# A change to a kernel

A Trainium2 kernel in raw Bass. Each change is traced through the code before it is run; then its result is given, and at the end why.

## The inputs

From the reference program:

~~~python
kernel_name = 'mk_gnn_resnorm_d1_gnn_r8_718a2d'
~~~

The reference program's inputs, by name, type and shape:

~~~text
x: float32 [6250, 64]
src: int32 [206250]
dst: int32 [206250]
edge_attr_64: float32 [206250, 64]
L0_gnn_Wq: float32 [3, 64, 64]
L0_gnn_bq: float32 [3, 64]
L0_gnn_Wk: float32 [3, 64, 64]
L0_gnn_bk: float32 [3, 64]
L0_gnn_Wv: float32 [3, 64, 64]
L0_gnn_bv: float32 [3, 64]
L0_gnn_We: float32 [3, 64, 64]
L0_gnn_Ws: float32 [3, 64, 64]
L0_gnn_bs: float32 [3, 64]
L0_gnn_ln_gamma: float32 [2, 64]
L0_gnn_ln_beta: float32 [2, 64]
~~~

## The kernel

This version passes the check below. Parts that the changes do not touch are left out, as marked.

~~~python
from contextlib import ExitStack
import concourse.bass as bass
from concourse import mybir
F32 = mybir.dt.float32
BF16 = mybir.dt.bfloat16
I32 = mybir.dt.int32
ALU = mybir.AluOpType
ACT = mybir.ActivationFunctionType
AX = mybir.AxisListType
N, E, D, L = 6250, 206250, 64, 3
P = 128
T = 13
EC = T * P
SLOTS = 4
GROUPS = -(-E // (EC * SLOTS))
C = GROUPS * SLOTS
W = 64
NWIN = -(-N // W)
U0B = 4
U0N = -(-(N + W) // (U0B * P))
NP = U0N * U0B * P
PAD_DST = 1 << 20
F2 = 2 * D
UC = F2 + 1
FP = 3 * D
UW = UC + D
SC = UC + 1
UPITCH = 160
BIG = 3.0e38
M_INIT = -1.5e38
LN_EPS = 1e-5
FORCE_GENERAL = 0
def gnn_kernel(nc, x, xT, src, dst, edge, w_qT, w_ke, w_sk, w_ve, w_vec, out, x_table, u_table):
    with ExitStack() as ctx:
        def sb(name, shape, dt=F32):
            return ctx.enter_context(nc.sbuf_tensor(name, shape, dt))
        def ps(name, shape, dt=F32):
            return ctx.enter_context(nc.psum_tensor(name, shape, dt))
        def sem(name):
            return ctx.enter_context(nc.semaphore(name))
        dst_i = sb("dst_i", [P, (C + 1) * T], I32)
# ... lines 42 to 73 left out
        u_win = [sb(f"u_win{s}", [P, UW]) for s in range(SLOTS)]
        x0 = [sb(f"x0{s}", [W, D]) for s in range(SLOTS)]
# ... lines 76 to 115 left out
        shift = sb("shift", [W, 1])
        big = sb("big", [P, max(U0N * U0B * UW, NWIN * SC)])
        u0_out = big[:, 0:U0N * U0B * UW].rearrange("p (b f) -> p b f", f=UW)
        all_flat = big[0:W, 0:NWIN * SC]
        all_state = all_flat.rearrange("p (w f) -> p w f", f=SC)
        u_ps = ps("u_ps", [P, 6, 512])
        neT_ps = u_ps[:, 5, :].bitcast(BF16).rearrange("p (j e) -> p j e", e=P)
        max_ps = ps("max_ps", [P, 512])
        agg_ps = ps("agg_ps", [P, 512])
        cmT = max_ps[0:W, 0:P]
        m_bc = max_ps[:, P:P + W]
# ... lines 127 to 132 left out
        def u_slot(t):
            return u_ps[:, t // 3, (t % 3) * UPITCH:(t % 3) * UPITCH + UC]
# ... lines 135 to 150 left out
        u0_copied = sem("u0_copied")
        x_stored = sem("x_stored")
        u_stored = sem("u_stored")
        out_stored = sem("out_stored")
        layer_stored = sem("layer_stored")
        layer_w = sem("layer_w")
        edge_loaded = [sem(f"edge_loaded{s}") for s in range(SLOTS)]
        rows_loaded = [sem(f"rows_loaded{s}") for s in range(SLOTS)]
        uwin_loaded = [sem(f"uwin_loaded{s}") for s in range(SLOTS)]
        x0_loaded = [sem(f"x0_loaded{s}") for s in range(SLOTS)]
        idx_ready = sem("idx_ready")
        rel_ready = sem("rel_ready")
# ... lines 163 to 186 left out
        sums_copied = sem("sums_copied")
        merged = sem("merged")
        aggT_done = sem("aggT_done")
        aggT_ready = sem("aggT_ready")
        dpos_ready = sem("dpos_ready")
        dinv_ready = sem("dinv_ready")
        some_ready = sem("some_ready")
        skip_ready = sem("skip_ready")
        o_done = sem("o_done")
        xo_ready = sem("xo_ready")
# ... lines 197 to 201 left out
        xn_ready = sem("xn_ready")
        xnew_ready = sem("xnew_ready")
        xnT_done = sem("xnT_done")
        xnT_ready = sem("xnT_ready")
        uo_done = sem("uo_done")
        uo_ready = sem("uo_ready")
        mx_ready = sem("mx_ready")
        mneg_ready = sem("mneg_ready")
        ex_ready = sem("ex_ready")
        lse_ready = sem("lse_ready")
        shift_ready = sem("shift_ready")
        logp_ready = sem("logp_ready")
        res_bns = sem("res_bns")
        res_mv = sem("res_mv")
        res_lnv = sem("res_lnv")
        res_rstd = sem("res_rstd")
        res_ready = sem("res_ready")
        sp_mark = sem("sp_mark")
        pool_mark = sem("pool_mark")
        pe_mark = sem("pe_mark")
        dve_mark = sem("dve_mark")
        win_free = sem("win_free")
        win_landed = sem("win_landed")
        win_loaded = sem("win_loaded")
        rows_stored = sem("rows_stored")
        rows_kept = sem("rows_kept")
        window_merged = sem("window_merged")
        state_set = sem("state_set")
        state_got = sem("state_got")
        N_WEIGHTS = 6
        STEPS = C * NWIN + NWIN
        block = ctx.enter_context(nc.Block())
        def rows(table, row):
            return table[bass.ds(row, W), :]
        @block.sync
        def _(sp):
            sp.dma_start(src_l[:, 0:C * T], src).then_inc(src_loaded, 16)
            sp.dma_start(dst_i[:], dst).then_inc(dst_loaded, 16)
            sp.dma_start(qT_sb[:], w_qT).then_inc(weights_loaded, 16)
            sp.dma_start(ke_sb[:], w_ke).then_inc(weights_loaded, 16)
            sp.dma_start(g_all[:, :, UC:UW], w_sk).then_inc(weights_loaded, 16)
            sp.dma_start(xT1[0:D, :], xT).then_inc(weights_loaded, 16)
            sp.dma_start(ve_all[:], w_ve).then_inc(weights_loaded, 16)
            sp.dma_start(vec_all[:], w_vec).then_inc(weights_loaded, 16)
            def load_edges(c, s):
                e = edge[bass.ds(c, 1), :, :].rearrange("a p (t d) -> (a p) t d", d=D)
                sp.dma_start(feat[s][:, :, D:F2], e).then_inc(edge_loaded[s], 16)
            def load(l, c, s, last):
                node = sp.value_load(dst_i[0:1, bass.ds(c * T, 1)], min_val=0, max_val=N - 1)
                load_edges(c, s)
                for h in range(2):
                    sp.dma_start(u_win[s][h * W:(h + 1) * W, :], rows(u_table, l * NP + node)).then_inc(uwin_loaded[s], 16)
                if last:
                    sp.dma_start(x0[s][:], rows(x, node)).then_inc(x0_loaded[s], 16)
            def store(l, c, s, last):
                node = sp.value_load(dst_i[0:1, bass.ds(c * T, 1)], min_val=0, max_val=N - 1)
                if last:
                    c1 = sp.snap(c + 1)
                    sp.wait_ge(res_ready, c1)
                    sp.dma_start(rows(out, node), xnew[s][:]).then_inc(out_stored, 16)
                    sp.wait_ge(out_stored, 16 * c1)
                else:
                    n = sp.snap(l * C + c)
                    x_row = sp.snap(l * NP + node)
                    u_row = sp.snap((l + 1) * NP + node)
                    sp.wait_ge(uo_ready, n + 1)
                    sp.dma_start(rows(x_table, x_row), xnew[s][:]).then_inc(x_stored, 16)
                    sp.dma_start(rows(u_table, u_row), u_out[s][:]).then_inc(u_stored, 16)
                    sp.wait_ge(x_stored, 16 * (n + 1))
                    sp.wait_ge(u_stored, 16 * (n + 1 + U0N))
                sp.sem_inc(sp_mark, 1)
            def sorted_layer(l, last):
                for s in range(SLOTS):
                    load(l, s, s, last)
                with sp.Fori(1, GROUPS) as g:
                    for s in range(SLOTS):
                        store(l, (g - 1) * SLOTS + s, s, last)
                        load(l, g * SLOTS + s, s, last)
                for s in range(SLOTS):
                    store(l, C - SLOTS + s, s, last)
                sp.sem_inc(layer_stored, 1)
            def load_window(row, j):
                sp.wait_ge(win_free, j + 1)
                sp.sem_inc(sp_mark, 1)
                for h in range(2):
                    sp.dma_start(u_win[0][h * W:(h + 1) * W, :], rows(u_table, row)).then_inc(win_landed, 16)
                sp.wait_ge(win_landed, 32)
                sp.sem_clear(win_landed)
                sp.sem_inc(win_loaded, 1)
            def general_layer(l, last):
                with sp.Fori(0, GROUPS) as g:
                    for s in range(SLOTS):
                        c = sp.snap(g * SLOTS + s)
                        load_edges(c, s)
                        with sp.Fori(0, NWIN) as w:
                            load_window(l * NP + w * W, l * STEPS + c * NWIN + w)
                with sp.Fori(0, NWIN) as w:
                    n = sp.snap(l * NWIN + w)
                    row = sp.snap(w * W)
                    if last:
                        sp.dma_start(x0[0][:], rows(x, row)).then_inc(rows_stored, 16)
                        sp.wait_ge(rows_stored, 16)
                        sp.sem_clear(rows_stored)
                    load_window(l * NP + row, l * STEPS + C * NWIN + w)
                    if last:
                        sp.wait_ge(res_ready, w + 1)
                        sp.dma_start(rows(out, row), xnew[0][:]).then_inc(rows_stored, 16)
                        sp.wait_ge(rows_stored, 16)
                    else:
                        x_row = sp.snap(l * NP + row)
                        u_row = sp.snap((l + 1) * NP + row)
                        sp.wait_ge(uo_ready, n + 1)
                        sp.dma_start(rows(x_table, x_row), xnew[0][:]).then_inc(rows_stored, 16)
                        sp.dma_start(rows(u_table, u_row), u_out[0][:]).then_inc(rows_stored, 16)
                        sp.wait_ge(rows_stored, 32)
                    sp.sem_clear(rows_stored)
                    sp.sem_inc(rows_kept, 1)
                sp.sem_inc(layer_stored, 1)
            for i in range(U0N):
                sp.wait_ge(u0_copied, i + 1)
                r = u_table[i * U0B * P:(i + 1) * U0B * P, :].rearrange("(b p) f -> p b f", p=P)
                sp.dma_start(r, u0_out[:, i * U0B:(i + 1) * U0B, :]).then_inc(u_stored, 16)
            for l in range(L - 1):
                sp.dma_start(x_table[l * NP:(l + 1) * NP, :], x).then_inc(x_filled, 16)
            sp.wait_ge(u_stored, 16 * U0N)
            sp.wait_ge(x_filled, 16 * (L - 1))
            sp.wait_ge(flag_ready, 1)
            general = sp.value_load(flag_i[:], min_val=0, max_val=1)
            with sp.If(general):
                with sp.Fori(0, L - 1) as l:
                    general_layer(l, False)
                general_layer(L - 1, True)
            with sp.Else():
                with sp.Fori(0, L - 1) as l:
                    sorted_layer(l, False)
                sorted_layer(L - 1, True)
                sp.wait_ge(out_stored, 16 * C)
                sp.wait_ge(x_stored, 16 * (L - 1) * C)
                sp.wait_ge(u_stored, 16 * ((L - 1) * C + U0N))
        @block.gpsimd
        def _(pool):
            nc.gpsimd.iota(iota_i[:], pattern=[[1, P]], base=0, channel_multiplier=0).then_inc(iota_ready, 1)
            nc.gpsimd.iota(diag_i[:], pattern=[[1, P]], base=0, channel_multiplier=-1).then_inc(iota_ready, 1)
            def gather(table, n1, s):
                pool.wait_ge(idx_ready, n1)
                pool.sem_inc(pool_mark, 1)
                for t in range(T):
                    nc.gpsimd.indirect_dma_start(
                        feat[s][:, t, 0:D], None, table, bass.IndirectOffsetOnAxis(idx[s][:, t:t + 1], 0),
                    ).then_inc(rows_loaded[s], 16)
            def layer(table, l):
                for s in range(SLOTS):
                    gather(table, l * C + s + 1, s)
                with pool.Fori(1, GROUPS) as g:
                    for s in range(SLOTS):
                        n1 = pool.snap((l * C + s + 1) + g * SLOTS)
                        pool.wait_ge(merged, n1 - SLOTS)
                        gather(table, n1, s)
            layer(x, 0)
# ... lines 361 to 364 left out
        def _(act):
            nc.scalar.preload_act_table_set("natural_log_exp_and_others")
            for l in range(L):
                act.wait_ge(g_mm, l + 1)
                act.wait_ge(weights_loaded, 16 * N_WEIGHTS)
                nc.scalar.activation(g_all[:, l, 0:UC], u_ps[0:D + 1, l, 0:UC], ACT.Copy, scale=D ** -0.5).then_inc(g_ready, 1)
            for i in range(U0N):
                act.wait_ge(u0_mm, i + 1)
                for h in range(2):
# ... lines 374 to 376 left out
            def mask_rows(n1):
                act.wait_ge(neT_done, n1)
                for half in (slice(0, W), slice(W, P)):
                    nc.scalar.activation(mT_by[half, 0, 0:(T + 1) // 2, :], neT_ps[0:W, 0:(T + 1) // 2, :], ACT.Copy,
                                         scale=-1.0, bias=1.0)
                    ins = nc.scalar.activation(mT_by[half, 1, 0:T // 2, :], neT_ps[W:P, 0:T // 2, :], ACT.Copy,
                                               scale=-1.0, bias=1.0)
                ins.then_inc(mT_ready, 1)
            def u_high(s):
                nc.scalar.copy(u_parts[:, 0:UC], u_win[s][:, 0:UC]).then_inc(high_ready, 1)
            def u_middle(n1):
                act.wait_ge(rest_ready, n1)
                nc.scalar.copy(u_parts[W:P, 0:UC], u_rest[W:P, :])
                nc.scalar.copy(u_mid[:], u_rest[0:W, :]).then_inc(mid_ready, 1)
            def copy_sums(k, n1):
                act.wait_ge(agg_done, n1)
                nc.scalar.copy(state[k][0:W, 0:UC], agg).then_inc(sums_copied, 1)
            def factor(m, n1):
                act.wait_ge(mdif_ready, n1)
                nc.scalar.activation(m_fac[0:m, :], m_dif[0:m, :], ACT.Exp).then_inc(mfac_ready, 1)
            def exponentials(n1):
                act.wait_ge(shifted, n1)
                nc.scalar.activation(prob[:], score[:], ACT.Exp).then_inc(prob_ready, 1)
            def copy_aggT(n1):
                act.wait_ge(aggT_done, n1)
                nc.scalar.copy(aggT[:], aggT_ps).then_inc(aggT_ready, 1)
            def inverse_std(n1, mv_done, ln_done, done):
                act.wait_ge(mv_done, n1)
                nc.scalar.activation(lnv[:], mv[:, 1:2], ACT.Ln, bias=eps_t[0:W, :]).then_inc(ln_done, 1)
                act.wait_ge(ln_done, n1)
                nc.scalar.activation(rstd[:], lnv[:], ACT.Exp, scale=-0.5).then_inc(done, 1)
            def node_std(n1, c1, last):
                if last:
                    act.wait_ge(mneg_ready, c1)
                    nc.scalar.activation(ex[:], xr[:], ACT.Exp, bias=mneg[:], accum_out=esum[:]).then_inc(ex_ready, 1)
                    act.wait_ge(ex_ready, c1)
                    nc.scalar.activation(lse[:], esum[:], ACT.Ln).then_inc(lse_ready, 1)
                    inverse_std(c1, res_mv, res_lnv, res_rstd)
                else:
                    inverse_std(n1, mv_ready, lnv_ready, rstd_ready)
            def node_copies(s, n1, last):
                if not last:
                    act.wait_ge(xnT_done, n1)
                    nc.scalar.copy(xnT[0:D, :], xnT_ps).then_inc(xnT_ready, 1)
                    act.wait_ge(uo_done, n1)
                    nc.scalar.copy(u_out[s][:], uo_ps).then_inc(uo_ready, 1)
            def layer_weights(l, last):
                nc.scalar.copy(ve_cur[:], ve_all[:, bass.ds(l, 1), :].rearrange("p a d -> p (a d)"))
                ins = nc.scalar.copy(vec_cur[:], vec_all[:, bass.ds(l, 1), :].rearrange("p a d -> p (a d)"))
                if not last:
                    ins = nc.scalar.copy(g_next[:], g_all[:, bass.ds(l + 1, 1), :].rearrange("p a d -> p (a d)"))
                ins.then_inc(layer_w, 1)
            def chunk(l, c, g1, s, last, before, more2):
                n = act.snap(l * C + c)
                n1 = act.snap(n + 1)
                if before:
                    copy_sums(1 - s % 2, n)
                act.wait_ge(old_done, n1)
                nc.scalar.copy(old[:], old_ps).then_inc(old_ready, 1)
                if before:
                    copy_aggT(n)
                factor(1, n1)
                exponentials(n1)
                if more2:
                    act.wait_ge(uwin_loaded[(s + 2) % SLOTS], 32 * (g1 + 1 if s >= SLOTS - 2 else g1))
                    act.wait_ge(u_gathered, n + 2)
                    u_high((s + 2) % SLOTS)
                if before:
                    node_std(n, c, last)
                if more2:
                    mask_rows(n + 3)
                    u_middle(n + 3)
                if before:
                    node_copies((s - 1) % SLOTS, n, last)
            def sorted_layer(l, last):
                layer_weights(l, last)
                act.wait_ge(uwin_loaded[0], 32 * (l * GROUPS + 1))
                u_high(0)
                u_middle(l * C + 1)
                mask_rows(l * C + 1)
                act.wait_ge(uwin_loaded[1], 32 * (l * GROUPS + 1))
                act.wait_ge(u_gathered, l * C + 1)
                u_high(1)
                u_middle(l * C + 2)
                mask_rows(l * C + 2)
                for s in range(SLOTS):
                    chunk(l, s, l * GROUPS + 1, s, last, s > 0, True)
                with act.Fori(1, GROUPS - 1) as g:
                    g1 = act.snap(l * GROUPS + g + 1)
                    for s in range(SLOTS):
                        chunk(l, g * SLOTS + s, g1, s, last, True, True)
                for s in range(SLOTS):
                    chunk(l, C - SLOTS + s, l * GROUPS + GROUPS, s, last, True, s < SLOTS - 2)
                n = act.snap(l * C + C)
                copy_sums(1, n)
                copy_aggT(n)
                node_std(n, C, last)
                node_copies(SLOTS - 1, n, last)
            def general_layer(l, last):
                layer_weights(l, last)
                with act.Fori(0, C * NWIN) as j:
                    n1 = act.snap(l * (C * NWIN) + j + 1)
                    act.wait_ge(win_loaded, l * STEPS + j + 1)
                    u_high(0)
                    u_middle(n1)
                    mask_rows(n1)
                    factor(W, n1)
                    exponentials(n1)
                    copy_sums(0, n1)
                with act.Fori(0, NWIN) as w:
                    n1 = act.snap(l * NWIN + w + 1)
                    copy_aggT(n1)
                    node_std(n1, w + 1, last)
                    node_copies(0, n1, last)
            act.wait_ge(flag_ready, 1)
            general = act.value_load(flag_i[:], min_val=0, max_val=1)
            with act.If(general):
                with act.Fori(0, L - 1) as l:
                    general_layer(l, False)
                general_layer(L - 1, True)
            with act.Else():
                with act.Fori(0, L - 1) as l:
                    sorted_layer(l, False)
                sorted_layer(L - 1, True)
        @block.vector
        def _(dve):
# ... lines 503 to 516 left out
            for l in range(1, L):
                nc.vector.tensor_scalar(src_l[:, l * C * T:(l + 1) * C * T], src_l[:, 0:C * T], float((l - 1) * NP), None, ALU.add)
            nc.vector.tensor_copy(src_l[:, L * C * T:], src_l[:, 0:SLOTS * T])
            dve.wait_ge(dst_loaded, 16)
            nc.vector.tensor_copy(dst_f[:], dst_i[:]).then_inc(dst_ready, 1)
            dve.wait_ge(iota_ready, 2)
            nc.vector.tensor_copy(iota_n[:], iota_i[:])
            nc.vector.tensor_scalar(wbase[:], iota_i[:, 0:NWIN], float(W), None, ALU.mult)
            nc.vector.tensor_scalar(row_id[:], diag_i[:, 0:1], -1.0, None, ALU.mult)
            nc.vector.tensor_scalar(ident[:], diag_i[:], 0.0, None, ALU.is_equal)
            nc.vector.tensor_scalar(ident_b[:], diag_i[:], 0.0, None, ALU.is_equal).then_inc(const_ready, 1)
            dve.wait_ge(const_ready, 2)
            dve.wait_ge(base_mm, 1)
# ... lines 530 to 533 left out
            dve.wait_ge(test_step, 1)
            nc.vector.tensor_scalar(sel_all[:], step_b[0:W + 1, :], row_id[0:W + 1, :], None, ALU.is_equal)
            nc.vector.memset(lim[:, C - 1:C], float(W - 1))
            nc.vector.tensor_scalar(lim[:, 0:C - 1], step_b[:, 1:C], float(W - 1), None, ALU.min).then_inc(test_step, 1)
            full = dst_f[:, 0:C * T].rearrange("p (c t) -> p c t", t=T)
            nc.vector.tensor_tensor(far[:], full, base_b[:, 0:C].unsqueeze(2).to_broadcast([P, C, T]),
# ... lines 540 to 547 left out
            nc.vector.tensor_reduce(bad[:, 0:1], wide[:], AX.XY, ALU.add)
            nc.vector.tensor_scalar(lim[:], step_b[:], float(W), None, ALU.is_gt).then_inc(test_step, 1)
            nc.vector.tensor_scalar(bad[:, 2:3], base_b[:, 0:1], 0.0, float(FORCE_GENERAL), ALU.is_gt, ALU.add)
            nc.vector.tensor_scalar(bad[:, 3:4], base_b[:, C - 1:C], float(N - W), None, ALU.is_lt)
            dve.wait_ge(test_step, 7)
            nc.vector.tensor_reduce(bad[:, 1:2], lim[:], AX.X, ALU.add).then_inc(test_step, 1)
            dve.wait_ge(test_step, 8)
            nc.vector.tensor_reduce(bad_n[:], bad[:], AX.X, ALU.add).then_inc(bad_ready, 1)
            dve.wait_ge(bad_mm, 1)
            nc.vector.tensor_scalar(flag_f[:], max_ps[0:1, 256:257], 1.0, None, ALU.min).then_inc(test_step, 1)
            dve.wait_ge(test_step, 9)
            nc.vector.tensor_copy(flag_i[:], flag_f[:]).then_inc(flag_ready, 1)
            def node_mask(c, base, k, n1):
                nc.vector.tensor_scalar(rel[:], dst_f[:, bass.ds(c * T, T)], base, None, ALU.subtract).then_inc(rel_ready, 1)
                dve.wait_ge(rel_ready, n1)
                nc.vector.tensor_tensor(ne[k][:], rel[:].unsqueeze(2).to_broadcast([P, T, W]),
                                        iota_n[:, 0:W].unsqueeze(1).to_broadcast([P, T, W]), ALU.not_equal).then_inc(ne_ready, 1)
            def u_remainder(s, n1):
                dve.wait_ge(high_ready, n1)
                nc.vector.tensor_tensor(u_rest[:], u_win[s][:, 0:UC], u_parts[:, 0:UC], ALU.subtract).then_inc(rest_ready, 1)
            def u_last(n1):
                dve.wait_ge(mid_ready, n1)
                nc.vector.tensor_tensor(u_parts[0:W, UC:2 * UC], u_rest[0:W, :], u_mid[:], ALU.subtract).then_inc(parts_ready, 1)
            def scores(s, g1, n1):
                dve.wait_ge(u_gathered, n1)
                dve.wait_ge(edge_loaded[s], 16 * g1)
                dve.wait_ge(rows_loaded[s], (16 * T) * g1)
                for t in range(T):
                    ins = nc.vector.tensor_tensor_reduce(dot_out[:, t, :], feat[s][:, t, 0:UC], u_slot(t), 1.0, 0.0,
                                                         ALU.mult, ALU.add, alpha[:, t:t + 1])
                ins.then_inc(dots_done, 1)
            def maxima(k, n1):
                dve.wait_ge(dots_done, n1)
                nc.vector.scalar_tensor_tensor(score[:], ne[k][:], -BIG, alpha[:].unsqueeze(2).to_broadcast([P, T, W]),
                                               ALU.mult, ALU.add).then_inc(score_ready, 1)
                dve.wait_ge(score_ready, n1)
                nc.vector.tensor_reduce(cmax[:], score[:].rearrange("p t n -> p n t"), AX.X, ALU.max).then_inc(cmax_ready, 1)
            def subtract_max(n1):
                dve.wait_ge(m_bc_done, n1)
                nc.vector.tensor_tensor(score[:], score[:], m_bc.unsqueeze(1).to_broadcast([P, T, W]),
                                        ALU.subtract).then_inc(shifted, 1)
            def node_inverse(k, s, n1):
                nc.vector.tensor_scalar(d_pos[:], state[k][0:W, F2:UC], 1e-30, None, ALU.max).then_inc(dpos_ready, 1)
                dve.wait_ge(dpos_ready, n1)
                nc.vector.reciprocal(d_inv[:], d_pos[:]).then_inc(dinv_ready, 1)
                dve.wait_ge(dinv_ready, n1)
                nc.vector.tensor_tensor(some[:], state[k][0:W, F2:UC], d_inv[:], ALU.mult).then_inc(some_ready, 1)
                dve.wait_ge(some_ready, n1)
                nc.vector.scalar_tensor_tensor(skip[:], vec_cur[:, 0:D], some[:], u_win[s][0:W, UC:UW], ALU.mult,
                                               ALU.add).then_inc(skip_ready, 1)
            def node_out(n1, c1, last):
                dve.wait_ge(o_done, n1)
                dve.wait_ge(skip_ready, n1)
                nc.vector.scalar_tensor_tensor(xo[:], o_ps, d_inv[:], skip[:], ALU.mult, ALU.add).then_inc(xo_ready, 1)
                dve.wait_ge(xo_ready, n1)
                nc.vector.tensor_scalar(xr[:], xo[:], 0.0, None, ALU.max).then_inc(xr_ready, 1)
                dve.wait_ge(xr_ready, n1)
                if last:
                    nc.vector.tensor_reduce(mx[:], xr[:], AX.X, ALU.max).then_inc(mx_ready, 1)
                    dve.wait_ge(mx_ready, c1)
                    nc.vector.tensor_scalar(mneg[:], mx[:], -1.0, None, ALU.mult).then_inc(mneg_ready, 1)
                else:
                    nc.vector.bn_stats(bns[:], xr[:]).then_inc(bns_ready, 1)
                    dve.wait_ge(bns_ready, n1)
                    dve.sem_inc(dve_mark, 1)
                    nc.vector.bn_aggr(mv[:], bns[:]).then_inc(mv_ready, 1)
            def node_norm(s, n1, c1, last, x0_here=None):
                if last:
                    dve.wait_ge(lse_ready, c1)
                    nc.vector.tensor_tensor(shift[:], mx[:], lse[:], ALU.add).then_inc(shift_ready, 1)
                    if x0_here is not None:
                        dve.wait_ge(x0_loaded[s], x0_here)
                    dve.wait_ge(shift_ready, c1)
                    nc.vector.scalar_tensor_tensor(xn[:], xr[:], shift[:], x0[s][:], ALU.subtract,
                                                   ALU.add).then_inc(logp_ready, 1)
                    dve.wait_ge(logp_ready, c1)
                    nc.vector.bn_stats(bns[:], xn[:]).then_inc(res_bns, 1)
                    dve.wait_ge(res_bns, c1)
                    dve.sem_inc(dve_mark, 1)
                    nc.vector.bn_aggr(mv[:], bns[:]).then_inc(res_mv, 1)
                    dve.wait_ge(res_rstd, c1)
                    nc.vector.tensor_scalar(xnew[s][:], xn[:], mv[:, 0:1], rstd[:], ALU.subtract, ALU.mult).then_inc(res_ready, 1)
                else:
                    dve.wait_ge(mv_ready, n1)
                    nc.vector.scalar_tensor_tensor(xn[:], xr[:], mv[:, 0:1], vec_cur[:, D:2 * D], ALU.subtract,
                                                   ALU.mult).then_inc(xn_ready, 1)
                    dve.wait_ge(rstd_ready, n1)
                    dve.wait_ge(xn_ready, n1)
                    nc.vector.scalar_tensor_tensor(xnew[s][:], xn[:], rstd[:], vec_cur[:, 2 * D:3 * D], ALU.mult,
                                                   ALU.add).then_inc(xnew_ready, 1)
            def merge(k, n1):
                dve.wait_ge(sums_copied, n1)
                dve.wait_ge(mfac_ready, n1)
                nc.vector.scalar_tensor_tensor(state[k][0:1, 0:UC], old[:, 0:UC], m_fac[0:1, :], state[k][0:1, 0:UC],
                                               ALU.mult, ALU.add).then_inc(merged, 1)
            def chunk(l, c, g1, s, last, before, more, more2):
                n = dve.snap(l * C + c)
                n1 = dve.snap(n + 1)
                k = s % 2
                ps = (s - 1) % SLOTS
                scores(s, g1, n1)
                if more:
                    u_last(n + 2)
                nc.vector.tensor_copy(idx[s][:], src_l[:, bass.ds((n + SLOTS) * T, T)]).then_inc(idx_ready, 1)
                if before:
                    dve.wait_ge(prob_ready, n)
                maxima(k, n1)
                if before:
                    merge(1 - k, n)
                nc.vector.tensor_copy(sel[:], sel_all[:, bass.ds(c, 1)]).then_inc(sel_ready, 1)
                dve.wait_ge(cmT_done, n1)
                nc.vector.tensor_reduce(cm[:], cmT, AX.X, ALU.max).then_inc(cm_ready, 1)
                if before:
                    dve.wait_ge(merged, n)
                    node_inverse(1 - k, ps, n)
                dve.wait_ge(cm_ready, n1)
                dve.wait_ge(old_ready, n1)
                nc.vector.tensor_tensor(cm[0:1, :], cm[0:1, :], old[:, UC:SC], ALU.max).then_inc(m_ready, 1)
                dve.wait_ge(m_ready, n1)
                nc.vector.tensor_scalar(diag[:], ident[0:W, 0:W], cm[:], M_INIT, ALU.mult, ALU.max).then_inc(diag_ready, 1)
                nc.vector.tensor_tensor(m_dif[0:1, :], old[:, UC:SC], cm[0:1, :], ALU.subtract).then_inc(mdif_ready, 1)
                nc.vector.tensor_scalar(state[k][0:W, UC:SC], cm[:], M_INIT, None, ALU.max)
                subtract_max(n1)
                if before:
                    node_out(n, c, last)
                if more2:
                    node_mask(c + 2, base_b[:, bass.ds(c + 2, 1)], k, n + 3)
                    u_remainder((s + 2) % SLOTS, n + 3)
                if before:
                    node_norm(ps, n, c, last, 16 * (g1 - (L - 1) * GROUPS - (s == 0)) if last else None)
            def sorted_layer(l, last):
                n0 = dve.snap(l * C)
                dve.wait_ge(layer_w, l + 1)
                node_mask(0, base_b[:, 0:1], 0, n0 + 1)
                u_remainder(0, n0 + 1)
                u_last(n0 + 1)
                node_mask(1, base_b[:, 1:2], 1, n0 + 2)
                u_remainder(1, n0 + 2)
                for s in range(SLOTS):
                    chunk(l, s, l * GROUPS + 1, s, last, s > 0, True, True)
                with dve.Fori(1, GROUPS - 1) as g:
                    g1 = dve.snap(l * GROUPS + g + 1)
                    for s in range(SLOTS):
                        chunk(l, g * SLOTS + s, g1, s, last, True, True, True)
                for s in range(SLOTS):
                    chunk(l, C - SLOTS + s, l * GROUPS + GROUPS, s, last, True, s < SLOTS - 1, s < SLOTS - 2)
                n = dve.snap(l * C + C)
                merge(1, n)
                dve.wait_ge(merged, n)
                node_inverse(1, SLOTS - 1, n)
                node_out(n, C, last)
                node_norm(SLOTS - 1, n, C, last, 16 * GROUPS if last else None)
            def general_step(l, c, g1, s, w):
                n1 = dve.snap(l * (C * NWIN) + c * NWIN + w + 1)
                m_old = all_flat[:, bass.ds(w * SC + UC, 1)]
                sums = all_flat[:, bass.ds(w * SC, UC)]
                node_mask(c, wbase[:, bass.ds(w, 1)], 0, n1)
                u_remainder(0, n1)
                u_last(n1)
                scores(s, g1, n1)
                maxima(0, n1)
                dve.wait_ge(cmT_done, n1)
                nc.vector.tensor_reduce(cm[:], cmT, AX.X, ALU.max).then_inc(cm_ready, 1)
                dve.wait_ge(cm_ready, n1)
                nc.vector.tensor_tensor(m_new[:], cm[:], m_old, ALU.max).then_inc(m_ready, 1)
                dve.wait_ge(m_ready, n1)
                nc.vector.tensor_scalar(diag[:], ident[0:W, 0:W], m_new[:], None, ALU.mult).then_inc(diag_ready, 1)
                nc.vector.tensor_tensor(m_dif[:], m_old, m_new[:], ALU.subtract).then_inc(mdif_ready, 1)
                subtract_max(n1)
                dve.wait_ge(sums_copied, n1)
                dve.wait_ge(mfac_ready, n1)
                nc.vector.scalar_tensor_tensor(sums, sums, m_fac[:], state[0][0:W, 0:UC], ALU.mult, ALU.add)
                nc.vector.tensor_copy(m_old, m_new[:]).then_inc(window_merged, 1)
                dve.wait_ge(window_merged, n1)
            def general_layer(l, last):
                dve.wait_ge(layer_w, l + 1)
                nc.vector.memset(all_flat, 0.0).then_inc(state_set, 1)
                dve.wait_ge(state_set, 2 * l + 1)
                nc.vector.memset(all_state[:, :, UC:SC], M_INIT).then_inc(state_set, 1)
                dve.wait_ge(state_set, 2 * l + 2)
                dve.sem_inc(dve_mark, 1)
                with dve.Fori(0, GROUPS) as g:
                    g1 = dve.snap(l * GROUPS + g + 1)
                    for s in range(SLOTS):
                        c = dve.snap(g * SLOTS + s)
                        with dve.Fori(0, NWIN) as w:
                            general_step(l, c, g1, s, w)
                        nc.vector.memset(m_dif[:], 0.0).then_inc(merged, 1)
                        dve.wait_ge(merged, l * C + c + 1)
                        nxt = dve.snap((l * C + c + SLOTS) * T)
                        nc.vector.tensor_copy(idx[s][:], src_l[:, bass.ds(nxt, T)]).then_inc(idx_ready, 1)
                with dve.Fori(0, NWIN) as w:
                    n1 = dve.snap(l * NWIN + w + 1)
                    nc.vector.tensor_copy(state[0][0:W, :], all_flat[:, bass.ds(w * SC, SC)]).then_inc(state_got, 1)
                    dve.wait_ge(state_got, n1)
                    dve.wait_ge(win_loaded, l * STEPS + C * NWIN + w + 1)
                    node_inverse(0, 0, n1)
                    node_out(n1, w + 1, last)
                    node_norm(0, n1, w + 1, last)
                    dve.wait_ge(rows_kept, n1)
            dve.wait_ge(flag_ready, 1)
            general = dve.value_load(flag_i[:], min_val=0, max_val=1)
            with dve.If(general):
                dve.wait_ge(u_stored, 16 * U0N)
                with dve.Fori(0, L - 1) as l:
                    general_layer(l, False)
                general_layer(L - 1, True)
            with dve.Else():
                with dve.Fori(0, L - 1) as l:
                    sorted_layer(l, False)
                sorted_layer(L - 1, True)
        @block.tensor
        def _(pe):
            pe.sem_inc(win_free, 1)
            pe.wait_ge(const_ready, 1)
            pe.wait_ge(dst_ready, 1)
            firsts = dst_f[0:1, :].rearrange("p (c t) -> p c t", t=T)[:, :, 0]
            nc.tensor.matmul(max_ps[:, 0:C + 1], ones[0:1, :], firsts, start=True, stop=True).then_inc(base_mm, 1)
            pe.wait_ge(weights_loaded, 16 * N_WEIGHTS)
            for l in range(L):
                nc.tensor.matmul(u_ps[0:D + 1, l, 0:UC], qT_sb[:, l, :], ke_sb[:, l, :], start=True, stop=True).then_inc(g_mm, 1)
            pe.wait_ge(g_ready, L)
            for i in range(U0N):
                if i >= 2:
                    pe.wait_ge(u0_copied, i - 1)
                for b in range(U0B):
                    r = (i * U0B + b) * P
                    ins = nc.tensor.matmul(u_ps[:, 2 * (i % 2) + b // 2, (b % 2) * 256:(b % 2) * 256 + UW], xT1[:, r:r + P],
                                           g_all[:, 0, :], start=True, stop=True)
                ins.then_inc(u0_mm, 1)
            pe.wait_ge(bad_ready, 1)
            pe.wait_ge(base_ready, 1)
            nc.tensor.matmul(max_ps[0:1, 256:257], bad_n[:], ones[:, 0:1], start=True, stop=True).then_inc(bad_mm, 1)
            def turn_mask(k, n1):
                pe.wait_ge(ne_ready, n1)
                for t in range(0, T, 2):
                    w = min(2, T - t) * W
                    ins = nc.tensor.transpose(neT_ps[0:w, t // 2, :], ne[k][:, t:t + w // W, :].rearrange("p t n -> p (t n)"),
                                              ident_b[:])
                ins.then_inc(neT_done, 1)
            def gather_u(n1):
                pe.wait_ge(mT_ready, n1)
                pe.wait_ge(parts_ready, n1)
                for t in range(T):
                    nc.tensor.matmul(u_slot(t), mT[:, t, :], u_parts[:, 0:UC], start=True, stop=False)
                    ins = nc.tensor.matmul(u_slot(t), mT[:, t, :], u_parts[:, UC:2 * UC], start=False, stop=True)
                ins.then_inc(u_gathered, 1)
            def turn_max(n1):
                pe.wait_ge(cmax_ready, n1)
                pe.sem_inc(pe_mark, 1)
                nc.tensor.transpose(cmT, cmax[:], ident[:]).then_inc(cmT_done, 1)
            def spread_max(n1):
                pe.wait_ge(diag_ready, n1)
                nc.tensor.matmul(m_bc, ones[0:W, :], diag[:], start=True, stop=True).then_inc(m_bc_done, 1)
            def sums(s, n1):
                pe.wait_ge(prob_ready, n1)
                for t in range(T):
                    ins = nc.tensor.matmul(agg, prob[:, t, :], feat[s][:, t, 0:UC], start=(t == 0), stop=(t == T - 1))
                ins.then_inc(agg_done, 1)
            def turn_sums(k):
                nc.tensor.transpose(aggT_ps, state[k][0:W, 0:F2], ident[0:W, 0:W]).then_inc(aggT_done, 1)
            def node_product(n1):
                pe.wait_ge(aggT_ready, n1)
                nc.tensor.matmul(o_ps, aggT[:], ve_cur[:], start=True, stop=True).then_inc(o_done, 1)
            def node_rows(s, n1):
                pe.wait_ge(xnew_ready, n1)
                pe.sem_inc(pe_mark, 1)
                nc.tensor.transpose(xnT_ps, xnew[s][:], ident[0:W, 0:W]).then_inc(xnT_done, 1)
                pe.wait_ge(xnT_ready, n1)
                nc.tensor.matmul(uo_ps, xnT[:], g_next[:], start=True, stop=True).then_inc(uo_done, 1)
            def chunk(l, c, s, last, before, more, more2):
                n = pe.snap(l * C + c)
                n1 = pe.snap(n + 1)
                k = s % 2
                turn_max(n1)
                if before:
                    pe.wait_ge(merged, n)
                    pe.sem_inc(pe_mark, 1)
                    turn_sums(1 - k)
                pe.wait_ge(sel_ready, n1)
                pe.sem_inc(pe_mark, 1)
                nc.tensor.matmul(old_ps, sel[:], state[1 - k][:], start=True, stop=True).then_inc(old_done, 1)
                spread_max(n1)
                if before:
                    node_product(n)
                if more:
                    gather_u(n + 2)
                if more2:
                    turn_mask(k, n + 3)
                if before:
                    pe.wait_ge(xo_ready, n)
                    pe.sem_inc(pe_mark, 1)
                sums(s, n1)
                if before and not last:
                    node_rows((s - 1) % SLOTS, n)
                    pe.wait_ge(uo_ready, n)
                    pe.sem_inc(pe_mark, 1)
            def sorted_layer(l, last):
                pe.wait_ge(layer_w, l + 1)
                turn_mask(0, l * C + 1)
                gather_u(l * C + 1)
                turn_mask(1, l * C + 2)
                for s in range(SLOTS):
                    chunk(l, s, s, last, s > 0, True, True)
                with pe.Fori(1, GROUPS - 1) as g:
                    for s in range(SLOTS):
                        chunk(l, g * SLOTS + s, s, last, True, True, True)
                for s in range(SLOTS):
                    chunk(l, C - SLOTS + s, s, last, True, s < SLOTS - 1, s < SLOTS - 2)
                n = pe.snap(l * C + C)
                pe.wait_ge(merged, n)
                pe.sem_inc(pe_mark, 1)
                turn_sums(1)
                node_product(n)
                if not last:
                    node_rows(SLOTS - 1, n)
                    pe.wait_ge(uo_ready, n)
            def general_layer(l, last):
                pe.wait_ge(layer_w, l + 1)
                pe.sem_inc(pe_mark, 1)
                with pe.Fori(0, GROUPS) as g:
                    for s in range(SLOTS):
                        with pe.Fori(0, NWIN) as w:
                            j = pe.snap((g * SLOTS + s) * NWIN + w)
                            n1 = pe.snap(l * (C * NWIN) + j + 1)
                            turn_mask(0, n1)
                            gather_u(n1)
                            turn_max(n1)
                            spread_max(n1)
                            sums(s, n1)
                            pe.wait_ge(window_merged, n1)
                            pe.sem_inc(win_free, 1)
                with pe.Fori(0, NWIN) as w:
                    n1 = pe.snap(l * NWIN + w + 1)
                    pe.wait_ge(state_got, n1)
                    pe.sem_inc(pe_mark, 1)
                    turn_sums(0)
                    node_product(n1)
                    if not last:
                        node_rows(0, n1)
                        pe.wait_ge(uo_ready, n1)
                    pe.wait_ge(rows_kept, n1)
                    pe.sem_inc(win_free, 1)
# ... lines 891 to 900 left out
def kernel(**inputs):
# ... lines 902 to 905 left out
    def chunked(edges, fill):
        full = np.concatenate([edges, np.full(C * EC - E, fill, edges.dtype)])
        return full.reshape(C, P, T).transpose(1, 0, 2)
# ... lines 909 to 927 left out
    aps = {k: nc.dram_tensor(k, v.shape, mybir.dt.from_np(v.dtype), kind="ExternalInput").ap() for k, v in arrays.items()}
    aps["out"] = nc.dram_tensor("out", (NP, D), F32, kind="ExternalOutput").ap()
    aps["x_table"] = nc.dram_tensor("x_table", ((L - 1) * NP, D), F32, kind="Internal").ap()
    aps["u_table"] = nc.dram_tensor("u_table", (L * NP, UW), F32, kind="Internal").ap()
# ... lines 932 to 935 left out
~~~

## The check

Each version is built for the chip and then run in the instruction-level simulator with its race detector on. The run must end, and the outputs must be finite and agree with the reference within bounds. A version can fail by a data race, a semaphore race, a deadlock, NaN or inf, wrong values, a read of memory that it has not written, or a refusal by the build. The simulator fills memory that was never written with NaN and refuses most reads of bytes that still belong to an earlier tile. The race detector takes semaphore waits and drains, with what follows from them, as order. Queue order serves between TensorE's matmuls and transposes, except in the row-tile case below; on another engine it does not order a compute instruction's write after an earlier compute instruction's read, whatever the distance. It also counts as data races, when nothing orders them, two engines on one PSUM bank and 32-partition quadrant, reads included; two matmuls from different row tiles of one tiling mode into one bank and quadrant; and two Pool instructions in which different Q7 cores both read or both write the same 16 partitions, the cores being counted from each operand's start partition. A wait on an engine's compute instruction covers its earlier compute instructions. Most reads of SBUF or PSUM bytes last written under another tensor's name are refused, padding included.

## Change 1, to the kernel above

~~~diff
--- before.py
+++ after.py
@@ -218,6 +218,7 @@
         res_ready = sem("res_ready")
         sp_mark = sem("sp_mark")
         pool_mark = sem("pool_mark")
+        act_mark = sem("act_mark")
         pe_mark = sem("pe_mark")
         dve_mark = sem("dve_mark")
         win_free = sem("win_free")
@@ -246,13 +247,21 @@
             def load_edges(c, s):
                 e = edge[bass.ds(c, 1), :, :].rearrange("a p (t d) -> (a p) t d", d=D)
                 sp.dma_start(feat[s][:, :, D:F2], e).then_inc(edge_loaded[s], 16)
-            def load(l, c, s, last):
+            def load(l, c, s, first):
                 node = sp.value_load(dst_i[0:1, bass.ds(c * T, 1)], min_val=0, max_val=N - 1)
+                u_row = sp.snap(l * NP + node)
+                if not first:
+                    free = sp.snap((l * C + c) - (SLOTS - 1))
+                    sp.wait_ge(merged, free)
+                    sp.sem_inc(sp_mark, 1)
+                    sp.wait_ge(skip_ready, free)
+                    sp.sem_inc(sp_mark, 1)
+                for h in range(2):
+                    sp.dma_start(u_win[s][h * W:(h + 1) * W, :], rows(u_table, u_row)).then_inc(uwin_loaded[s], 16)
                 load_edges(c, s)
-                for h in range(2):
-                    sp.dma_start(u_win[s][h * W:(h + 1) * W, :], rows(u_table, l * NP + node)).then_inc(uwin_loaded[s], 16)
-                if last:
-                    sp.dma_start(x0[s][:], rows(x, node)).then_inc(x0_loaded[s], 16)
+            def load_x(c, s):
+                node = sp.value_load(dst_i[0:1, bass.ds(c * T, 1)], min_val=0, max_val=N - 1)
+                sp.dma_start(x0[s][:], rows(x, node)).then_inc(x0_loaded[s], 16)
             def store(l, c, s, last):
                 node = sp.value_load(dst_i[0:1, bass.ds(c * T, 1)], min_val=0, max_val=N - 1)
                 if last:
@@ -272,11 +281,15 @@
                 sp.sem_inc(sp_mark, 1)
             def sorted_layer(l, last):
                 for s in range(SLOTS):
-                    load(l, s, s, last)
+                    load(l, s, s, True)
+                    if last:
+                        load_x(s, s)
                 with sp.Fori(1, GROUPS) as g:
                     for s in range(SLOTS):
+                        load(l, g * SLOTS + s, s, False)
                         store(l, (g - 1) * SLOTS + s, s, last)
-                        load(l, g * SLOTS + s, s, last)
+                        if last:
+                            load_x(g * SLOTS + s, s)
                 for s in range(SLOTS):
                     store(l, C - SLOTS + s, s, last)
                 sp.sem_inc(layer_stored, 1)
@@ -414,7 +427,10 @@
                     inverse_std(c1, res_mv, res_lnv, res_rstd)
                 else:
                     inverse_std(n1, mv_ready, lnv_ready, rstd_ready)
-            def node_copies(s, n1, last):
+            def node_copies(s, n1, last, ending=False):
+                if ending and not last:
+                    act.wait_ge(u_stored, 16 * (n1 - SLOTS + U0N))
+                    act.sem_inc(act_mark, 1)
                 if not last:
                     act.wait_ge(xnT_done, n1)
                     nc.scalar.copy(xnT[0:D, :], xnT_ps).then_inc(xnT_ready, 1)
@@ -426,7 +442,7 @@
                 if not last:
                     ins = nc.scalar.copy(g_next[:], g_all[:, bass.ds(l + 1, 1), :].rearrange("p a d -> p (a d)"))
                 ins.then_inc(layer_w, 1)
-            def chunk(l, c, g1, s, last, before, more2):
+            def chunk(l, c, g1, s, last, before, more2, ending=False):
                 n = act.snap(l * C + c)
                 n1 = act.snap(n + 1)
                 if before:
@@ -447,7 +463,7 @@
                     mask_rows(n + 3)
                     u_middle(n + 3)
                 if before:
-                    node_copies((s - 1) % SLOTS, n, last)
+                    node_copies((s - 1) % SLOTS, n, last, ending)
             def sorted_layer(l, last):
                 layer_weights(l, last)
                 act.wait_ge(uwin_loaded[0], 32 * (l * GROUPS + 1))
@@ -466,12 +482,12 @@
                     for s in range(SLOTS):
                         chunk(l, g * SLOTS + s, g1, s, last, True, True)
                 for s in range(SLOTS):
-                    chunk(l, C - SLOTS + s, l * GROUPS + GROUPS, s, last, True, s < SLOTS - 2)
+                    chunk(l, C - SLOTS + s, l * GROUPS + GROUPS, s, last, True, s < SLOTS - 2, True)
                 n = act.snap(l * C + C)
                 copy_sums(1, n)
                 copy_aggT(n)
                 node_std(n, C, last)
-                node_copies(SLOTS - 1, n, last)
+                node_copies(SLOTS - 1, n, last, True)
             def general_layer(l, last):
                 layer_weights(l, last)
                 with act.Fori(0, C * NWIN) as j:
@@ -611,7 +627,13 @@
                     dve.wait_ge(bns_ready, n1)
                     dve.sem_inc(dve_mark, 1)
                     nc.vector.bn_aggr(mv[:], bns[:]).then_inc(mv_ready, 1)
-            def node_norm(s, n1, c1, last, x0_here=None):
+            def node_norm(s, n1, c1, last, x0_here=None, ending=False):
+                if ending:
+                    if last:
+                        dve.wait_ge(out_stored, 16 * (c1 - SLOTS))
+                    else:
+                        dve.wait_ge(x_stored, 16 * (n1 - SLOTS))
+                        dve.sem_inc(dve_mark, 1)
                 if last:
                     dve.wait_ge(lse_ready, c1)
                     nc.vector.tensor_tensor(shift[:], mx[:], lse[:], ALU.add).then_inc(shift_ready, 1)
@@ -640,7 +662,7 @@
                 dve.wait_ge(mfac_ready, n1)
                 nc.vector.scalar_tensor_tensor(state[k][0:1, 0:UC], old[:, 0:UC], m_fac[0:1, :], state[k][0:1, 0:UC],
                                                ALU.mult, ALU.add).then_inc(merged, 1)
-            def chunk(l, c, g1, s, last, before, more, more2):
+            def chunk(l, c, g1, s, last, before, more, more2, ending=False):
                 n = dve.snap(l * C + c)
                 n1 = dve.snap(n + 1)
                 k = s % 2
@@ -674,7 +696,7 @@
                     node_mask(c + 2, base_b[:, bass.ds(c + 2, 1)], k, n + 3)
                     u_remainder((s + 2) % SLOTS, n + 3)
                 if before:
-                    node_norm(ps, n, c, last, 16 * (g1 - (L - 1) * GROUPS - (s == 0)) if last else None)
+                    node_norm(ps, n, c, last, 16 * (g1 - (L - 1) * GROUPS - (s == 0)) if last else None, ending)
             def sorted_layer(l, last):
                 n0 = dve.snap(l * C)
                 dve.wait_ge(layer_w, l + 1)
@@ -690,13 +712,13 @@
                     for s in range(SLOTS):
                         chunk(l, g * SLOTS + s, g1, s, last, True, True, True)
                 for s in range(SLOTS):
-                    chunk(l, C - SLOTS + s, l * GROUPS + GROUPS, s, last, True, s < SLOTS - 1, s < SLOTS - 2)
+                    chunk(l, C - SLOTS + s, l * GROUPS + GROUPS, s, last, True, s < SLOTS - 1, s < SLOTS - 2, True)
                 n = dve.snap(l * C + C)
                 merge(1, n)
                 dve.wait_ge(merged, n)
                 node_inverse(1, SLOTS - 1, n)
                 node_out(n, C, last)
-                node_norm(SLOTS - 1, n, C, last, 16 * GROUPS if last else None)
+                node_norm(SLOTS - 1, n, C, last, 16 * GROUPS if last else None, True)
             def general_step(l, c, g1, s, w):
                 n1 = dve.snap(l * (C * NWIN) + c * NWIN + w + 1)
                 m_old = all_flat[:, bass.ds(w * SC + UC, 1)]
~~~

### Trace

1. The diff, in order.
 - New semaphore `act_mark`.
 - SP `load`: takes `first`; snaps `u_row`; for later groups waits `merged` and `skip_ready` at `free`; writes `u_win[s]` before `feat[s]`. The x0 load moves to `load_x`.
 - SP `sorted_layer`: `load` of chunk c now precedes `store` of c-4; `load_x` follows the store.
 - ACT `node_copies`, `chunk` and the tail: with `ending`, a wait on `u_stored` before `u_out[s]` is written.
 - DVE `node_norm`, `chunk` and the tail: with `ending`, a wait on `out_stored` or `x_stored` before `xnew[s]` is written.

2. Constants. EC = 13*128 = 1664, EC*SLOTS = 6656, GROUPS = 31, C = 124. U0N = ceil(6314/512) = 13, NP = 6656. SP order in a layer is load 0..3, then load 4, store 0, load 5, store 1, ..., load 123, store 119, then stores 120..123.

3. Is `u_win[s]` free when load(c) overwrites it? For global n = l*C+c, `free` = n-3, the count reached by chunk n-4. For c = 4 in layer 0 that is 1 (chunk 0); for c = 123 it is 120 (chunk 119). Its readers for chunk n-4 are three. ACT `u_high` raises `high_ready`. DVE `u_remainder` waits on that. `node_inverse` reads columns UC:UW and raises `skip_ready`. A wait on `skip_ready` >= n-3 covers that last read and the DVE instructions before it. One of those is `u_remainder`, which had itself waited for ACT. All readers are covered, both partition halves included.

4. Is the edge half of `feat[s]` free? DVE `scores` reads it, and PE `sums` reads it into `agg`. `merge` waits `sums_copied`, whose ACT copy waits `agg_done`. So `merged` >= n-3 follows the last matmul of chunk n-4 on `feat[s]`, and `scores` is earlier on DVE. The Pool gather writes columns 0:D, which are disjoint from D:F2, and already waits on `merged`. This closes at `dve.wait_ge(sums_copied, n1)`.

5. Loads with `first` True have no wait. At layer start SP has finished all stores of the previous layer. store(123) waited `uo_ready` for its chunk, and `uo_ready` follows `xnew_ready`, `skip_ready` and `merged`. Layer 0 has no earlier user in the sorted path. Nothing is open there.

6. What did the old order protect besides the input buffers? `xnew[s]` and `u_out[s]` of chunk m-4 must be stored before chunk m rewrites them. The rewrite of `xnew` happens in DVE chunk m+1, after `scores` waited `edge_loaded` for m+1. SP issues that load after store(m-4) has waited `x_stored` and `u_stored`. First trip: m = 4 is written in chunk 5, load 5 follows store 0. Middle: m = 60 is written in chunk 61, load 61 follows store 56. Last with a load: m = 122 is written in chunk 123, load 123 follows store 118. For m = 0..3 the former user belongs to the previous layer, fully stored.

7. m = 123 has no chunk 124 and so no later load. Its predecessor's store(119) comes after load 123. In the tail, `node_norm` receives n = l*C+124 and waits `x_stored` >= 16*(n-4). Store(119) waits for exactly 16*(l*C+120). In the last layer c1 = 124 gives `out_stored` >= 16*120, again store(119). The missing order is supplied.

8. `u_out[s]` on ACT: in chunk m+1 `exponentials` waits `shifted` of m+1, raised after DVE `scores(m+1)`, and `node_copies` comes later. So steady chunks inherit step 6. The tail waits `u_stored` >= 16*(n-4+13), and store(119) waits 16*(l*C+119+1+13), the same value. The PE reads of `xnew` are earlier than `uo_ready`, which SP waited before issuing the `x_table` DMA, so `x_stored` covers them too.

9. Is a deadlock possible? load(c) needs `merged` and `skip_ready` of c-4, both raised in DVE chunk c-3. DVE chunk c-3 needs its own edges, rows, and the `u_high` of c-1 later in the chunk; these come from loads up to c-1. ACT first needs load(c) in chunk c-2. store(c-4) needs ACT chunk c-3, whose lookahead reaches only window c-1, loaded already. The ending waits ask for store(m-4), which needs `uo_ready` or `res_ready` of m-4, four chunks behind, and loads up to m. At the tail store(119) needs load 123, which needs chunk 119 merged in chunk 120. No cycle.

10. Semaphore races. `uwin_loaded[s]` gets 32 per load. The next load on the slot follows `skip_ready`, which follows the ACT wait through `high_ready`. `edge_loaded[s]` is waited by DVE before it raises `merged`. `x_stored`, `u_stored` and `out_stored` have one DMA in flight at a time, since `store` waits for the full count before the next. The Trainium skill warns that two DMAs in flight on one semaphore can fill a count early; here a value of 16k means k stores landed. `merged` and `skip_ready` are raised by DVE alone.

11. `x0[s]`: `load_x` stands after store(c-4), which waited `res_ready` following the read of `x0[s]`. Counts are one per slot and group as before: for chunk 4, `x0_loaded[0]` reaches 32, and DVE in chunk 5 waits 16*(2-0) = 32. It closes.

12. DRAM: early window loads read `u_table` rows l*NP+node to at most l*6656+6249+63, below (l+1)*6656. The stores that may overlap write region l+1, and rows of region l were all stored before the layer began. In the last layer stores go to `out`. No overlap and no out-of-range row.

13. Build matters. `sp.snap(l * NP + node)` has the form of `x_row` in `store`; `free` subtracts 3 from a value of at least 4. `act_mark` is defined, and the printed semaphores plus the left-out lines stay under the 256 on the core, of which some are reserved. The last-layer DVE wait on `out_stored` has no mark after it, but another wait and a tensor instruction follow, a form `scores` also has. Register use on SP cannot be totalled from the print; the snaps are few.

14. Weighing. No unordered access was found, no cycle and no miscounted wait. The riskiest access is the tail write of `xnew[3]` against store(119), closed by `dve.wait_ge(x_stored, 16 * (n1 - SLOTS))` and its `out_stored` twin; next is the early `u_win[s]` load, closed by `sp.wait_ge(skip_ready, free)`. The forecast is a pass, with some doubt left for builder limits on SP.

Verdict before the run: it passes the check (chance of passing: 88 in 100).

### Result

The version passed the check.

## Why change 1 passed

A near version failed with a data race:

~~~text
RaceCondition: Single-core race (core 0)
WRITE(xnew3) without proper synchronization with prior op READ(xnew3) that updates x_stored to 1920, but this WRITE only waited on x_stored >= 1904. The prior op is SDMA packets on HWDGE queue of SP (qSPDynamicHW) engines 0,1,2,3,4,5,6,7,8,9,10,11,12,13,14,15 (#633 on engine 0).
Prior Instruction I-941 :  SP DMACopy out=[dt.float32@x_table_set:R[SP_tmp_939][[64, 64], [1, 64]], R64[SP_bcreg1_lo:SP_bcreg1_hi]] in=[dt.float32@xnew3_set:[[64, 64], [1, 64]], R64[SP_bcreg1_lo:SP_bcreg1_hi]] queue=qSPDynamicHW mode=Copy oob_is_err=True cce_op=AluOpType.bypass single_packet=False ant_dge_precooked=False  update:S[x_stored]+=16
[cut]
~~~

From that version to this one (the hunks that bear on the fault; 6 others are left out):

~~~diff
--- before.py
+++ after.py
@@ -427,5 +428,8 @@
                 else:
                     inverse_std(n1, mv_ready, lnv_ready, rstd_ready)
-            def node_copies(s, n1, last):
+            def node_copies(s, n1, last, ending=False):
+                if ending and not last:
+                    act.wait_ge(u_stored, 16 * (n1 - SLOTS + U0N))
+                    act.sem_inc(act_mark, 1)
                 if not last:
                     act.wait_ge(xnT_done, n1)
@@ -479,10 +483,10 @@
                         chunk(l, g * SLOTS + s, g1, s, last, True, True)
                 for s in range(SLOTS):
-                    chunk(l, C - SLOTS + s, l * GROUPS + GROUPS, s, last, True, s < SLOTS - 2)
+                    chunk(l, C - SLOTS + s, l * GROUPS + GROUPS, s, last, True, s < SLOTS - 2, True)
                 n = act.snap(l * C + C)
                 copy_sums(1, n)
                 copy_aggT(n)
                 node_std(n, C, last)
-                node_copies(SLOTS - 1, n, last)
+                node_copies(SLOTS - 1, n, last, True)
             def general_layer(l, last):
                 layer_weights(l, last)
@@ -624,5 +628,11 @@
                     dve.sem_inc(dve_mark, 1)
                     nc.vector.bn_aggr(mv[:], bns[:]).then_inc(mv_ready, 1)
-            def node_norm(s, n1, c1, last, x0_here=None):
+            def node_norm(s, n1, c1, last, x0_here=None, ending=False):
+                if ending:
+                    if last:
+                        dve.wait_ge(out_stored, 16 * (c1 - SLOTS))
+                    else:
+                        dve.wait_ge(x_stored, 16 * (n1 - SLOTS))
+                        dve.sem_inc(dve_mark, 1)
                 if last:
                     dve.wait_ge(lse_ready, c1)
@@ -709,5 +719,5 @@
                 node_inverse(1, SLOTS - 1, n)
                 node_out(n, C, last)
-                node_norm(SLOTS - 1, n, C, last, 16 * GROUPS if last else None)
+                node_norm(SLOTS - 1, n, C, last, 16 * GROUPS if last else None, True)
             def general_step(l, c, g1, s, w):
                 n1 = dve.snap(l * (C * NWIN) + c * NWIN + w + 1)
~~~

The input loads were also the order that kept output buffers safe. `load` of chunk c now precedes `store` of c-4. When DVE rewrites `xnew[s]` for chunk m, it has already waited on the load of m+1, and SP issued that load after store(m-4) had waited for its counts. Only m = 123 lacks a following load: its newest one is load 123, issued after store(118) and before store(119). In the kernel before the change, store(119) stood ahead of load 123, and that order protected the rewrite.

The near version lacks the ending waits. Its message names the write of `xnew3` against the `x_table` DMA that takes `x_stored` to 1920 = 16*120, store(119) in layer 0, while the write was covered only to 1904 = 16*119, store(118). Here the tail `node_norm` runs `dve.wait_ge(x_stored, 16 * (n1 - SLOTS))` with n1 = 124, exactly 1920; its `out_stored` twin gives 16*120 in the last layer. The ACT wait `16 * (n1 - SLOTS + U0N)` is 16*133 in layer 0, store(119)'s own count, and guards `u_out[3]`. A run lacking only that ACT wait: not run.

The rule comes from the check and the message: a compute engine's write needs a wait that covers the earlier read by a DMA on SP's queue. The Trainium skill agrees that only the full completion count shows a DMA finished.

On a chip. No chip run of this version is shown, and a pass in the simulator leaves that open.

The trace in hindsight. The forecast was right. Steps 6 and 7 decided it: step 6 found the order that later loads supply, and step 7 found that chunk 123 has none and matched the tail wait to store(119), the pair and the 1920 of the message. Step 8 did the same for `u_out`.

Step 10 is false in "have one DMA in flight at a time": the setup loop issues 13 DMAs on `u_stored` with no wait on it between them. The wait for `16 * U0N` = 208 before any layer makes this harmless.

Step 13 rested on left-out lines for the semaphore total and on a guess for SP registers; the pass settles both for the build. The other counts recompute correctly.

To carry over. When loads are moved ahead of stores in a slot ring, check what order those loads gave to the output buffers, above all for the last chunk, which no later load follows, and match each replacement wait to the exact count of the store that frees the slot.
